# A change to a kernel

A Trainium2 kernel in raw Bass. Each change is traced through the code before it is run; then its result is given, and at the end why.

## The inputs

From the reference program:

~~~python
kernel_name = 'mk_macaron_d1_jaxref_r4_aebc8a'
_drawn_inputs = setup_inputs
def setup_inputs(seed: int=0):
    np.random.seed(seed)
    _w = jnp.asarray
    def _L0_attn_setup():
        import jax, jax.numpy as jnp
        import numpy as np
        NUM_HEADS = 16
        LN_EPS = 1e-05
        FEAT_EPS = 0.0001
        key = jax.random.key(seed)
        ks = jax.random.split(key, 4)
        B, L, D = (2, 512, 256)
        scale = 0.02
        return {'x': jax.random.normal(ks[0], (B, L, D), dtype=jnp.float32), 'Wqkv': jax.random.normal(ks[1], (3 * D, D), dtype=jnp.float32) * scale, 'bqkv': jnp.zeros((3 * D,), dtype=jnp.float32), 'Wout': jax.random.normal(ks[2], (D, D), dtype=jnp.float32) * scale, 'bout': jnp.zeros((D,), dtype=jnp.float32), 'gamma': jnp.ones((D,), dtype=jnp.float32), 'beta': jnp.zeros((D,), dtype=jnp.float32)}
    _L0_attn_in = _L0_attn_setup()
    def _L0_ffn_setup():
        import jax, jax.numpy as jnp
        import numpy as np
        BLOCK = 16
        _GRID = jnp.array([0.0, 0.5, 1.0, 1.5, 2.0, 3.0, 4.0, 6.0], dtype=jnp.float32)
        _MID = jnp.array([0.25, 0.75, 1.25, 1.75, 2.5, 3.5, 5.0], dtype=jnp.float32)
        def fp4_quant_dequant(x):
            shape = x.shape
            xb = x.reshape(shape[:-1] + (shape[-1] // BLOCK, BLOCK))
            scale = jnp.max(jnp.abs(xb), axis=-1, keepdims=True) / 6.0
            scale = jnp.maximum(scale, jnp.float32(1e-12))
            xn = xb / scale
            idx = jnp.searchsorted(_MID, jnp.abs(xn))
            q = _GRID[idx] * jnp.sign(xn) * scale
            return q.reshape(shape)
        def fp4_linear(x, w):
            xq = fp4_quant_dequant(x)
            wq = fp4_quant_dequant(w)
            return jnp.einsum('bsk,nk->bsn', xq, wq)
        key = jax.random.key(seed)
        k1, k2, k3, k4 = jax.random.split(key, 4)
        H, I = (256, 704)
        x = jax.random.normal(k1, (4, 1024, H), dtype=jnp.float32)
        w_gate = jax.random.normal(k2, (I, H), dtype=jnp.float32) * 0.02
        w_up = jax.random.normal(k3, (I, H), dtype=jnp.float32) * 0.02
        w_down = jax.random.normal(k4, (H, I), dtype=jnp.float32) * 0.02
        return {'x': x, 'w_gate': w_gate, 'w_up': w_up, 'w_down': w_down}
    _L0_ffn_in = _L0_ffn_setup()
    _d = {'L0_attn_x': _L0_attn_in['x'], 'L0_attn_Wqkv': _L0_attn_in['Wqkv'], 'L0_attn_bqkv': _L0_attn_in['bqkv'], 'L0_attn_Wout': _L0_attn_in['Wout'], 'L0_attn_bout': _L0_attn_in['bout'], 'L0_attn_gamma': _L0_attn_in['gamma'], 'L0_attn_beta': _L0_attn_in['beta'], 'L0_ffn_w_gate': _L0_ffn_in['w_gate'], 'L0_ffn_w_up': _L0_ffn_in['w_up'], 'L0_ffn_w_down': _L0_ffn_in['w_down']}
    _x0 = _d['L0_attn_x']
    _d['L0_attn_x'] = jax.random.normal(jax.random.fold_in(jax.random.key(seed), 1), (16, 1024, 256), dtype=_x0.dtype)
    del _x0
    return _d
def setup_inputs(seed=0):
    import zlib
    import numpy as np
    out = dict(_drawn_inputs(seed))
    spreads = {'L0_attn_bqkv': (0.0, 0.1),
     'L0_attn_bout': (0.0, 0.1),
     'L0_attn_gamma': (1.0, 0.2),
     'L0_attn_beta': (0.0, 0.1)}
    factors = {'L0_ffn_w_gate': 3.281, 'L0_ffn_w_up': 3.259, 'L0_ffn_w_down': 3.286}
    for name, (base, spread) in spreads.items():
        noise = np.random.default_rng([zlib.crc32(name.encode()), seed]).standard_normal(out[name].shape)
        drawn = base * np.exp(spread * noise) if base else spread * noise
        out[name] = jnp.asarray(drawn.astype(out[name].dtype))
    for name, factor in factors.items():
        out[name] = (out[name] * factor).astype(out[name].dtype)
    return out
~~~

## The kernel

This version passes the check below. Parts that the changes do not touch are left out, as marked.

~~~python
from contextlib import ExitStack
import concourse.bass as bass
from concourse import mybir
F32 = mybir.dt.float32
F16 = mybir.dt.float16
BF16 = mybir.dt.bfloat16
I16 = mybir.dt.int16
I32 = mybir.dt.int32
ALU = mybir.AluOpType
ACT = mybir.ActivationFunctionType
AXX = mybir.AxisListType.X
RMAX = bass.bass_isa.ReduceOp.max
P = 128
D = 256
DC = D // P
INNER = 704
WP = 88
WT = INNER // WP
BLK = 16
XB = D // BLK
HB = INNER // BLK
HEADS, E = 16, 16
LN_EPS = 1e-5
FEAT_EPS = 1e-4
# ... lines 25 to 32 left out
HLC = HL // P
HIC = -(-INNER // P)
# ... lines 35 to 41 left out
def column(ap, t):
    return ap[:, bass.ds(t, 1)]
def valid(t, n):
    return not isinstance(t, int) or 0 <= t < n
# ... lines 46 to 57 left out
def macaron(nc, x, wqkv, bqkv, wout, bout, gamma, beta, wg, wu, wd, out):
    B, L, _ = x.shape
    N = B * L // P
# ... lines 61 to 63 left out
    with ExitStack() as whole:
        def sem(name):
            return whole.enter_context(nc.semaphore(name))
        def sbuf(name, shape, dt=F32, scope=whole):
            return scope.enter_context(nc.sbuf_tensor(name, shape, dt))
        x_sb = sbuf("x_sb", [P, N, D])
# ... lines 70 to 73 left out
        unscale = sbuf("unscale", [P, 4])
        ident = sbuf("ident", [P, P])
        ident16 = sbuf("ident16", [P, P], F16)
        minus_half = sbuf("minus_half", [P, 1])
# ... lines 78 to 82 left out
        attn_added = sem("attn_added")
        ffn_sems = {n: sem("ffn_" + n) for n in FFN_SEMS}
        for half in range(2):
# ... lines 86 to 90 left out
def prepare_ffn(nc, sem, sbuf, x_sb, wg, wu, wd, wgu_hi, wgu_lo, wd_hi, wd_lo, unscale, ident, ident16, minus_half, eps, minus_one, offsets):
    NG = WT * XB
    ND = DC * HB
    with ExitStack() as scope:
        def sb(name, shape, dt=F32):
            return sbuf(name, shape, dt, scope)
        names = ("gate", "up", "down")
        rows = (WP, WP, P)
# ... lines 99 to 101 left out
        scale = [sb(f"scale_{n}", [r, b]) for n, r, b in zip(names, rows, nblk)]
# ... lines 103 to 118 left out
        ps = scope.enter_context(nc.psum_tensor("ps_prep", [P, 4, 1024], F16))
# ... lines 120 to 152 left out
            def then(ins):
                nonlocal n_step
                n_step += 1
                ins.then_inc(step, 1)
                dve.wait_ge(step, n_step)
# ... lines 158 to 193 left out
        def _(pe):
            pe.wait_ge(ident_done, 4)
            for s, (w, width, src, _) in enumerate(sets):
# ... lines 197 to 199 left out
                for j, a in enumerate(src):
                    last = nc.tensor.transpose(ps[:, s % 4, j * width:(j + 1) * width], a, ident16[:width, :width])
                last.then_inc(t_done, 1)
        @block.scalar
        def _(act):
            for w in range(3):
                act.wait_ge(val_ready, w + 1)
                if w < 2:
                    last = nc.scalar.activation(hi[w], value(w), ACT.Copy)
                else:
                    for a in (0, INNER):
                        last = nc.scalar.activation(hi[2][:, :, a:a + INNER], value(w), ACT.Copy)
# ... lines 212 to 224 left out
X_AHEAD = 4
W = INNER + D
def ffn(nc, S, sbuf, N, half, x_sb, x_t, out_t, wgu_hi, wgu_lo, wd_hi, wd_lo, unscale, minus_half, eps, minus_one, offsets,
        x_loaded, attn_added, stored):
    base, round_base = half * N, half * (N + X_AHEAD)
    AHEAD, BEHIND = 6, 6
    with ExitStack() as scope:
        def sb(name, shape, dt=F32):
            return sbuf(f"ffn{half}_{name}", shape, dt, scope)
        def pair(name, shape, dt=F32):
            return [sb(f"{name}{j}", shape, dt) for j in range(2)]
        def psum(name, shape, dt=F32):
            return scope.enter_context(nc.psum_tensor(f"ffn{half}_{name}", shape, dt))
# ... lines 238 to 242 left out
        scale = pair("scale", [P, W // BLK])
        y = sb("y", [P, W])
        quarter = sb("quarter", [P, W], I16)
        odd = sb("odd", [P, W], F16)
# ... lines 247 to 261 left out
        def ready(eng, name, t, k=1, per=1):
            eng.wait_ge(S[name], (t + base) * per + k)
        def freed(eng, name, t, bufs, per=1):
            before = t + base - bufs + 1
            if not (isinstance(before, int) and before <= 0):
                eng.wait_ge(S[name], before * per)
        def turned(eng, name, t, par):
            eng.wait_ge(S[name + ("_even", "_odd")[par]], (t + base - par) * 8 + 16)
# ... lines 270 to 274 left out
        def round_freed(eng, name, r, bufs):
            before = r + X_AHEAD + round_base - bufs + 1
# ... lines 277 to 285 left out
        def _(sp):
# ... lines 287 to 291 left out
            def step(i, par):
                tx, th, tl, to = i + 2, i - 2, i + 14, i - 6
# ... lines 294 to 316 left out
        def _(dve):
            def step(i, par):
                oth = 1 - par
                th, tx, ta = i, i + X_AHEAD, i - 4
# ... lines 321 to 336 left out
                    nc.vector.tensor_scalar(scale[par][:, at], amax[:, at], 1.0 / (6.0 * HALF_MIN), MIN_SCALE / HALF_MIN, ALU.mult, ALU.max).then_inc(S["scale"], 1)
# ... lines 338 to 349 left out
                if back:
# ... lines 351 to 355 left out
                    nc.vector.tensor_scalar(q[oth][:, back].bitcast(I16), odd[:, back].bitcast(I16), TO_CODE, TO_CODE, ALU.add, ALU.subtract).then_inc(S["q"], 1)
# ... lines 357 to 360 left out
                if valid(tx, N):
                    ready(dve, "x_scale_hi", tx)
                    nc.vector.tensor_tensor(x_scale_lo[par][:], scale[par][:, HB:], x_scale_hi[par][:], ALU.subtract).then_inc(S["x_scale_lo"], 1)
                if valid(th - 1, N):
                    ready(dve, "h_scale_hi", th - 1)
                    nc.vector.scalar_tensor_tensor(h_scale_lo[oth][:], scale[oth][:, 0:HB], h_rpow2[oth][:], h_scale_hi[oth][:], ALU.mult, ALU.subtract).then_inc(S["h_scale_lo"], 1)
# ... lines 367 to 370 left out
                if valid(th, N):
                    ready(dve, "h_pow2", th)
                    nc.vector.tensor_scalar(h_rpow2[par][:].bitcast(I32), h_pow2[par][:].bitcast(I32), -1.0, RPOW2_BITS, ALU.mult, ALU.add).then_inc(S["h_rpow2"], 1)
            pipeline(dve, step, N, AHEAD, BEHIND)
        @block.gpsimd
        def _(pool):
            def step(i, par):
                th, tx, ts = i - 2, i + 2, i + 5
                oth = 1 - par
                if valid(ts, N):
                    ready(pool, "var", ts)
                    freed(pool, "xn", ts, 2)
                    nc.gpsimd.tensor_tensor(rstd[oth][:], var[oth][:], eps[:], ALU.add).then_inc(S["var_eps"], 1)
                    ready(pool, "var_eps", ts)
                    nc.gpsimd.tensor_tensor(rstd[oth][:], rstd[oth][:], minus_half[:], ALU.pow).then_inc(S["rstd"], 1)
# ... lines 386 to 404 left out
        def _(act):
            def step(i, par):
                oth = 1 - par
                tg, ts, tm, tn = i, i - 1, i + 6, i + 5
                back = in_round(i - 1)
                if valid(tg, N):
                    ready(act, "gate_done", tg)
                    freed(act, "h", tg, 1)
                    nc.scalar.activation(silu[:], ps_gu[par][:, 0:INNER], ACT.Silu, scale=unscale[:, 0:1]).then_inc(S["silu"], 1)
                if back:
                    round_ready(act, "y", i - 1)
                    round_freed(act, "odd", i - 1, 1)
                    nc.scalar.activation(quarter[:, back], y[:, back], ACT.Identity, bias=offsets[:, 0:1], scale=4.0 / HALF_MIN).then_inc(S["quarter"], 1)
                if valid(tm, N):
                    if half == 0:
                        act.wait_ge(x_loaded, (tm + 1) * 16)
                    else:
                        act.wait_ge(attn_added, tm + 1)
                    freed(act, "shift", tm, 2)
                    nc.scalar.activation(scaled_x[:], x_sb[:, tm, :], ACT.Copy, scale=-1.0 / (16.0 * D), accum_out=neg_mean[par][:]).then_inc(S["neg_mean"], 1)
# ... lines 425 to 427 left out
                if valid(ts, N):
                    ready(act, "h_rpow2", ts)
                    freed(act, "h_split", ts, 2)
                    nc.scalar.activation(h_scale_hi[oth][:], scale[oth][:, 0:HB], ACT.Copy, scale=h_rpow2[oth][:]).then_inc(S["h_scale_hi"], 1)
                    nc.scalar.activation(column(h_unscale, ts), h_pow2[oth][:], ACT.Copy, scale=unscale[:, 2:3]).then_inc(S["h_unscale"], 1)
                if valid(tm, N):
                    nc.scalar.activation(squares[par][:], x_sb[:, tm, :], ACT.Square, bias=neg_mean[par][:], scale=1.0 / 16.0, accum_out=var[par][:]).then_inc(S["var"], 1)
# ... lines 435 to 437 left out
                if back:
                    round_ready(act, "quarter", i - 1)
                    round_freed(act, "q", i - 1, 1)
                    nc.scalar.activation(odd[:, back], quarter[:, back], ACT.Identity, bias=offsets[:, 1:2], scale=HALF_MIN / 4.0).then_inc(S["odd"], 1)
                if valid(tn, N):
                    nc.scalar.activation(hx[oth][:, INNER:], x_sb[:, tn, :], ACT.Identity, bias=shift[oth][:], scale=rstd[oth][:]).then_inc(S["xn"], 1)
            pipeline(act, step, N, AHEAD, BEHIND)
        @block.tensor
        def _(pe):
            def step(i, par):
                tg, td = i, i - 4
                if valid(tg, N):
# ... lines 450 to 452 left out
                    terms = [(c, wgu_hi, c % DC) for c in range(2 * DC)] + [(c, wgu_lo, c) for c in range(DC)]
                    for s, (a, b) in enumerate(GU_SLICES):
                        for n, (c, w, k) in enumerate(terms):
                            last = nc.tensor.matmul(ps_gu[par][:, a:b], xT[par][:, c, :], w[:, k, a:b], start=(n == 0), stop=(n == len(terms) - 1))
                        if s == 1:
                            last.then_inc(S["gate_done"], 1)
                    last.then_inc(S["up_done"], 1)
                if valid(td, N):
                    turned(pe, "hT", td, par)
                    freed(pe, "added", td, 1)
                    terms = [(c, wd_hi) for c in range(HLC)] + [(c, wd_lo) for c in range(HIC)]
                    for n, (c, w) in enumerate(terms):
                        last = nc.tensor.matmul(ps_down[:, 0:D], hT[par][:, c, :], w[:, c, :], start=(n == 0), stop=(n == len(terms) - 1))
# ... lines 466 to 472 stand in the diff
PAIRS = P // (2 * E)
VW = E + 1
def attention(nc, sem, sbuf, N, CH, x_sb, wqkv, bqkv, wout, bout, gamma, beta, ident, ident16, minus_half, minus_one, eps, ffn_added, attn_added):
    with ExitStack() as scope:
        def sb(name, shape, dt=F32, into=scope):
            return sbuf("attn_" + name, shape, dt, into)
        def pair(name, shape, dt=F32):
            return [sb(f"{name}{j}", shape, dt) for j in range(2)]
        def psum(name, shape, dt=F32, into=scope):
            return into.enter_context(nc.psum_tensor("attn_" + name, shape, dt))
        S = {n: sem("attn_" + n) for n in ATTN_SEMS}
        wqkv_hi = sb("wqkv_hi", [P, DC, 3 * D], F16)
        wqkv_lo = sb("wqkv_lo", [P, DC, 3 * D], F16)
        unscale = sb("unscale", [P, 2])
        wout_hi = sb("wout_hi", [P, DC, D], F16)
        wout_lo = sb("wout_lo", [P, DC, D], F16)
        o_scale = sb("o_scale", [P, 2])
        bqk3 = sb("bqk3", [P, 2 * D], BF16)
        one = sb("one", [P, 1])
        v_bias = sb("v_bias", [P, D])
        rows = sb("rows", [P, 3, D])
        causal = sb("causal", [P, SUB])
# ... lines 495 to 510 stand in the diff
        shift = pair("shift", [P, 1])
        xn = sb("xn", [P, D])
        x_hl = pair("x_hl", [P, 2 * D], F16)
# ... lines 514 to 525 stand in the diff
        den, rden = sb("den", [P, HEADS]), sb("rden", [P, HEADS])
        o = sb("o", [P, D])
        o_hl = pair("o_hl", [P, 2 * D], F16)
        oT = pair("oT", [P, 2 * DC, P], F16)
# ... lines 530 to 540 stand in the diff
        SET_UP = 5
        block = scope.enter_context(nc.Block())
        def ready(eng, name, t, k=1, per=1):
            eng.wait_ge(S[name], t * per + k)
        def freed(eng, name, t, bufs, per=1):
            before = t - bufs + 1
            if not (isinstance(before, int) and before <= 0):
# ... lines 548 to 554 stand in the diff
            return diag[:].rearrange("p c h -> p (c h)").unsqueeze(2).to_broadcast([P, HEADS, VW])
        def placed(eng, t, par):
            eng.wait_ge(S[("v_eo_even", "v_eo_odd")[par]], (t - par) * 32 + 64)
        def turned(eng, name, t, par):
            eng.wait_ge(S[name + ("_even", "_odd")[par]], (t - par) * 8 + 16)
        def turned_before(eng, name, t, par):
            if not (isinstance(t, int) and t < 2):
                turned(eng, name, t - 2, par)
        @block.sync
        def _(sp):
            def step(i, par):
                tx, tv, to, oth = i + 3, i + 1, i - 1, 1 - par
                even_odd = ("_even", "_odd")[oth]
                if valid(tv, N):
# ... lines 569 to 572 left out
                    for s in range(2):
                        for a in range(2):
                            sp.dma_start(v_eo[oth][half(a), s, a], v_nat[oth][half(s), a]).then_inc(S["v_eo" + even_odd], 16)
# ... lines 576 to 579 left out
                    sp.sem_inc(S["turn"], 1)
                    sp.dma_start_transpose(xT[oth][:], x_hl[oth][:]).then_inc(S["xT" + even_odd], 16)
                if valid(to, N):
                    ready(sp, "o_split", to)
                    sp.sem_inc(S["turn"], 1)
                    freed(sp, "proj_done", to, 2)
                    sp.sem_inc(S["turn"], 1)
                    sp.dma_start_transpose(oT[oth][:], o_hl[oth][:]).then_inc(S["oT" + even_odd], 16)
            sp.wait_ge(set_up, SET_UP)
            pipeline(sp, step, N, AHEAD, BEHIND, ATTN_TURN)
        @block.vector
# ... lines 591 to 638 stand in the diff
                    ready(dve, "den", tm)
                    nc.vector.reciprocal(rden[:], den[:]).then_inc(S["rden"], 1)
                    ready(dve, "rden", tm)
                    freed(dve, "o_split", tm, 1)
                    nc.vector.scalar_tensor_tensor(o[:].rearrange("p (h e) -> p h e", e=E), ps_num[:, :, 0:E], o_scale[:, 0:1],
# ... lines 644 to 651 stand in the diff
                    nc.vector.tensor_tensor(first[:], half_state(0), own_head(), ALU.mult).then_inc(S["kv_first"], 1)
                if valid(i, N) and not (isinstance(i, int) and i == N - 1):
                    freed(dve, "before", i, 1)
                    nc.vector.scalar_tensor_tensor(second[:], half_state(1), column(keep, i + 1), own_head(), ALU.mult, ALU.mult).then_inc(S["kv_second"], 1)
            dve.wait_ge(set_up, SET_UP)
            pipeline(dve, step, N, AHEAD, BEHIND, ATTN_TURN)
        @block.gpsimd
        def _(pool):
            nc.gpsimd.memset(before[0][:], 0.0).then_inc(set_up, 1)
            for j in range(2):
                nc.gpsimd.memset(v_nat[j][:], 1.0).then_inc(set_up, 1)
                nc.gpsimd.memset(v_eo[j][:], 0.0).then_inc(set_up, 1)
# ... lines 664 to 670 stand in the diff
                if valid(tn, N):
                    ready(pool, "stats", tn)
                    freed(pool, "xn", tn, 2)
                    nc.gpsimd.tensor_tensor(rstd[oth][:], mv[oth][:, 1:2], eps[:], ALU.add).then_inc(S["var"], 1)
                if valid(to, N):
                    ready(pool, "kv_first", to)
                    if not (isinstance(to, int) and to == 0):
                        pool.wait_ge(S["before"], to)
                    freed(pool, "num_done", to, 2)
                    nc.gpsimd.tensor_tensor(mid[oth][:], before[oth][:], first[:], ALU.add).then_inc(S["mid"], 1)
                if valid(i, N):
                    k = expo[par][:, DC:2 * DC, :].rearrange("p c (s t) -> p c s t", s=2)
                    nc.gpsimd.tensor_scalar(k_eo[par][:, :, :, 0, :], k, FEAT_EPS, even[:], ALU.add, ALU.mult).then_inc(S["k_even"], 1)
                    nc.gpsimd.tensor_scalar(k_eo[par][:, :, :, 1, :], k, FEAT_EPS, odd[:], ALU.add, ALU.mult).then_inc(S["k_odd"], 1)
                if valid(tn, N):
                    ready(pool, "var", tn)
                    nc.gpsimd.tensor_tensor(rstd[oth][:], rstd[oth][:], minus_half[:], ALU.pow).then_inc(S["rstd"], 1)
                if valid(tz, N):
                    ready(pool, "z_stats", tz)
                    if not (isinstance(tz, int) and tz < 2):
                        pool.wait_ge(attn_added, tz - 1)
# ... lines 692 to 705 stand in the diff
                if valid(to, N):
                    ready(pool, "o_hi", to)
                    nc.gpsimd.tensor_tensor(o_hl[oth][:, D:], o[:], o_hl[oth][:, 0:D], ALU.subtract).then_inc(S["o_split"], 1)
            pipeline(pool, step, N, AHEAD, BEHIND, ATTN_TURN)
        @block.scalar
        def _(act):
            def step(i, par):
# ... lines 713 to 736 stand in the diff
                    nc.scalar.activation(xn[:], x_sb[:, tn, :], ACT.Identity, bias=shift[oth][:], scale=rstd[oth][:]).then_inc(S["xn"], 1)
                    ready(act, "xn", tn)
                    turned_before(act, "xT", tn, oth)
                    nc.scalar.activation(x_hl[oth][:, 0:D], xn[:], ACT.Copy).then_inc(S["x_hi"], 1)
                if valid(to, N):
                    ready(act, "o_ready", to)
                    turned_before(act, "oT", to, oth)
                    nc.scalar.activation(o_hl[oth][:, 0:D], o[:], ACT.Copy).then_inc(S["o_hi"], 1)
            pipeline(act, step, N, AHEAD, BEHIND, ATTN_TURN)
        def three_terms(aT, hi, lo):
            return [(aT[:, c], w[:, c % DC]) for c, w in [(c, hi) for c in range(2 * DC)] + [(c, lo) for c in range(DC)]]
        @block.tensor
# ... lines 749 to 761 stand in the diff
                    terms = three_terms(xT[oth], wqkv_hi, wqkv_lo)
                    for col in range(2 * DC):
                        at = slice(col * P, (col + 1) * P)
                        nc.tensor.matmul(ps_qk[:, col, :], bqk3[:, at], ones3[:], start=True, stop=False)
# ... lines 766 to 774 stand in the diff
                if valid(tn, N):
                    ready(pe, "mid", tn)
                    if not (isinstance(tn, int) and tn == 0):
                        pe.wait_ge(S["before"], tn)
                    ready(pe, "q_feat", tn)
                    placed(pe, tn, oth)
                    ready(pe, "masked", tn)
                    freed(pe, "o_ready", tn, 1)
                    for c in range(DC):
# ... lines 784 to 803 stand in the diff
                    ready(pe, "v_nat", i)
                    freed(pe, "kv_first", i, 1)
                    if not (isinstance(i, int) and i == 0):
                        pe.wait_ge(S["kv_second"], i)
                    for c in range(DC):
                        for s in range(2):
                            own = v_nat[par][half(s), :, c * PAIRS:(c + 1) * PAIRS, :].rearrange("p a j w -> p j a w")
# ... lines 811 to 828 stand in the diff
        raw_qkv, raw_out = raw[:, 0:QT, :], raw[:, QT:, :]
        hi = sbuf("qkvo_hi", [P, QT + DC, D], F16, scope)
        lo = sbuf("qkvo_lo", [P, QT + DC, D], F16, scope)
        top, gtop, pow2, up2 = [sbuf("qkvo_" + n, [P, 2], F32, scope) for n in ("top", "gtop", "pow2", "up2")]
        v_top, o_up, o_down = [sbuf("qkvo_" + n, [P, 1], F32, scope) for n in ("v_top", "o_up", "o_down")]
        bqk_rows = sbuf("bqk_rows", [3, 2 * D], F32, scope)
        spare3 = sbuf("spare3", [3, 2, 2 * D], F32, scope)
# ... lines 836 to 848 stand in the diff
        def _(sp):
            sp.dma_start(raw_qkv, wqkv.rearrange("(t p) k -> p t k", p=P)).then_inc(loaded, 16)
            sp.dma_start(raw_out, wout.rearrange("(t p) k -> p t k", p=P)).then_inc(loaded, 16)
            sp.dma_start(bqk_rows[:], bqkv[0:2 * D].unsqueeze(0).to_broadcast([3, 2 * D])).then_inc(loaded, 16)
            for a in range(2):
                of_a = bqkv[2 * D:3 * D].rearrange("(j a e) -> a j e", a=2, e=E)[a]
                sp.dma_start(v_bias[:, a * P:(a + 1) * P].rearrange("p (j e) -> p j e", e=E), of_a.unsqueeze(0).to_broadcast([P, HEADS // 2, E])).then_inc(loaded, 16)
            for j, v in enumerate((bout, gamma, beta)):
                sp.dma_start(rows[:, j, :], v.unsqueeze(0).to_broadcast([P, D])).then_inc(loaded, 16)
        @block.gpsimd
        def _(pool):
            nc.gpsimd.memset(causal_all[:], 1.0).then_inc(filled, 1)
            nc.gpsimd.memset(diag[:], 1.0).then_inc(filled, 1)
            nc.gpsimd.memset(keep[:], 1.0).then_inc(filled, 1)
            nc.gpsimd.memset(feat_eps[:], FEAT_EPS).then_inc(done, 1)
            nc.gpsimd.memset(ones3[:], 1.0).then_inc(done, 1)
            nc.gpsimd.memset(bqk3[:], 0.0).then_inc(zero_rows, 1)
            nc.gpsimd.memset(bout3[:], 0.0).then_inc(zero_rows, 1)
            nc.gpsimd.memset(one[:], 1.0).then_inc(done, 1)
            pool.wait_ge(filled, 3)
            nc.gpsimd.affine_select(out=causal_all[:], in_=causal_all[:], compare_op=ALU.is_ge, fill=0.0, base=0,
                                    pattern=[[1, P]], channel_multiplier=-1).then_inc(causal_ready, 1)
            nc.gpsimd.affine_select(out=diag[:], in_=diag[:], compare_op=ALU.is_ge, fill=0.0, base=0,
                                    pattern=[[0, DC], [-E, 2 * PAIRS]], channel_multiplier=1).then_inc(chosen, 1)
            pool.wait_ge(chosen, 1)
            nc.gpsimd.affine_select(out=diag[:], in_=diag[:], compare_op=ALU.is_ge, fill=0.0, base=E - 1,
                                    pattern=[[0, DC], [E, 2 * PAIRS]], channel_multiplier=-1).then_inc(diag_ready, 1)
            nc.gpsimd.memset(keep[:].rearrange("p (b c) -> p b c", c=CH)[:, :, 0:1], 0.0).then_inc(done, 1)
# ... lines 877 to 879 left out
        def _(dve):
            n_step = 0
            def then(ins):
                nonlocal n_step
                n_step += 1
                ins.then_inc(step, 1)
                dve.wait_ge(step, n_step)
            dve.wait_ge(loaded, 16 * LOADS)
            parts = (slice(0, QT), slice(QT, QT + DC))
            for w, at in enumerate(parts):
                last = nc.vector.tensor_reduce(top[:, w:w + 1], raw[:, at, :].rearrange("p t k -> p (t k)"), AXX, ALU.max, apply_absolute_value=True)
            last.then_inc(top_ready, 1)
            then(nc.vector.tensor_reduce(v_top[:], v_bias[:], AXX, ALU.max, apply_absolute_value=True))
            dve.wait_ge(causal_ready, 1)
            for a in range(2):
                at = slice(a * SUB, (a + 1) * SUB)
# ... lines 896 to 905 stand in the diff
            then(nc.vector.tensor_scalar(pow2[:], gtop[:], 1e-30, None, ALU.max))
            then(nc.vector.scalar_tensor_tensor(o_down[:], pow2[:, 0:1], float(D), v_top[:], ALU.mult, ALU.add))
            for p2 in (pow2, o_down):
                then(nc.vector.tensor_scalar(p2[:].bitcast(I32), p2[:].bitcast(I32), EXP_MASK, None, ALU.bitwise_and))
            then(nc.vector.reciprocal(up2[:], pow2[:]))
            then(nc.vector.reciprocal(o_up[:], o_down[:]))
            then(nc.vector.tensor_scalar(unscale[:, 0:1], pow2[:, 0:1], 1.0 / WS, None, ALU.mult))
            nc.vector.tensor_scalar(unscale[:, 1:2], pow2[:, 0:1], -1.0 / WS, None, ALU.mult).then_inc(done, 1)
            nc.vector.tensor_scalar(o_scale[:, 0:1], o_up[:], WS, None, ALU.mult).then_inc(done, 1)
            then(nc.vector.tensor_scalar(o_down[:], o_down[:], 1.0 / WS, None, ALU.mult))
# ... lines 916 to 932 left out
            for w, at in enumerate(parts):
# ... lines 934 to 936 left out
                nc.vector.tensor_tensor(l, values, h, ALU.subtract).then_inc(split_ready, 1)
        sets = []
        for w, ts in enumerate((range(QT), range(QT, QT + DC))):
# ... lines 940 to 942 left out
        def _(pe):
            for n, (w, src, _, _) in enumerate(sets):
# ... lines 945 to 947 left out
                for c in range(DC):
                    last = nc.tensor.transpose(ps16[:, n % 4, c * P:(c + 1) * P], src[:, c * P:(c + 1) * P], ident16[:])
                last.then_inc(t_done, 1)
        @block.scalar
        def _(act):
            for n, (w, _, dst, col) in enumerate(sets):
                act.wait_ge(t_done, n + 1)
                for c in range(DC):
# ... lines 956 to 959 left out
                    last = nc.scalar.activation(cols, src, ACT.Copy)
                last.then_inc(t_copied, 1)
# ... lines 962 to 979 left out
~~~

## The check

Each version is built for the chip and then run in the instruction-level simulator with its race detector on. The run must end, and the outputs must be finite and agree with the reference within bounds. A version can fail by a data race, a semaphore race, a deadlock, NaN or inf, wrong values, a read of memory that it has not written, or a refusal by the build. The simulator fills memory that was never written with NaN and refuses most reads of bytes that still belong to an earlier tile.

## Change 1, to the kernel above

~~~diff
--- before.py
+++ after.py
@@ -466,7 +466,7 @@
                     last.then_inc(S["down_done"], 1)
             pipeline(pe, step, N, AHEAD, BEHIND)
 ATTN_SEMS = ("sums", "stats", "var", "rstd", "shift", "xn", "x_hi", "x_split", "turn", "xT_even", "xT_odd", "qk_done", "relu", "exp", "feat", "k_even", "k_odd",
-             "q_feat", "q_rows", "v_done", "v_nat", "v_eo_even", "v_eo_odd", "kT_done", "k_nat", "scores_done", "masked", "kv_done", "kv_first", "kv_second",
+             "q_feat", "v_done", "v_nat", "v_eo_even", "v_eo_odd", "kT_done", "k_nat", "scores_done", "masked", "kv_done", "kv_first", "kv_second",
              "mid", "before", "num_done", "den", "rden", "o_ready", "o_hi", "o_split", "oT_even", "oT_odd", "proj_done",
              "z_sums", "z_stats", "z_var", "z_rstd", "z_gamma", "x_beta")
 SUB = P // 2
@@ -495,16 +495,14 @@
         diag = sb("diag", [P, DC, 2 * PAIRS])
         even = sb("even", [P, 1])
         odd = sb("odd", [P, 1])
-        of_pair = sb("of_pair", [P, 2])
-        of_pair_eps = sb("of_pair_eps", [P, 2])
         z_eps = sb("z_eps", [P, 1])
         ones3 = sb("ones3", [P, P], BF16)
         bout3 = sb("bout3", [P, D], BF16)
         feat_eps = sb("feat_eps", [P, 1])
         keep = sb("keep", [P, N])
         prepare_attention(nc, sem, sbuf, N, CH, wqkv, bqkv, wout, bout, gamma, beta, ident, ident16, wqkv_hi, wqkv_lo, unscale, wout_hi, wout_lo, o_scale, bqk3, one,
-                          v_bias, rows, causal, diag, even, odd, of_pair, of_pair_eps, z_eps, ones3, bout3, feat_eps, keep)
-        AHEAD, BEHIND = 4, 4
+                          v_bias, rows, causal, diag, even, odd, z_eps, ones3, bout3, feat_eps, keep)
+        AHEAD, BEHIND = 4, 5
         bn6 = sb("bn6", [P, 6])
         mv = pair("mv", [P, 2])
         rstd = pair("rstd", [P, 1])
@@ -514,12 +512,11 @@
         xT = pair("xT", [P, 2 * DC, P], F16)
         expo = pair("expo", [P, 2 * DC, P])
         q_feat = pair("q_feat", [P, DC, P])
-        q_rows = pair("q_rows", [P, DC, 2, P])
         k_eo = pair("k_eo", [P, DC, 2, 2, SUB])
         k_nat = sb("k_nat", [P, D])
         v_nat = pair("v_nat", [P, 2, HEADS // 2, VW])
         v_eo = pair("v_eo", [P, 2, 2, HEADS // 2, VW])
-        scores = sb("scores", [P, 2, DC, 2, 2, SUB])
+        scores = sb("scores", [P, PAIRS, DC, 2, SUB])
         first, second = sb("first", [P, HEADS, VW]), sb("second", [P, HEADS, VW])
         mid = pair("mid", [P, HEADS, VW])
         before = pair("before", [P, HEADS, VW])
@@ -530,11 +527,9 @@
         z_bn6 = sb("z_bn6", [P, 6])
         z_mv = pair("z_mv", [P, 2])
         z_rstd = pair("z_rstd", [P, 1])
-        zg = sb("zg", [P, D])
-        ps_kT_v = psum("ps_kT_v", [P, 512])
+        zg = pair("zg", [P, D])
         ps_qk = psum("ps_qk", [P, 2 * DC, P])
-        ps_z = psum("ps_z", [P, 512])
-        ps_sc = psum("ps_sc", [P, 2, DC, 2, 2, SUB])
+        ps_sc = psum("ps_sc", [P, PAIRS, 2, DC * 2 * SUB])
         ps_num = psum("ps_num", [P, HEADS, VW])
         ps_kv = psum("ps_kv", [P, 2, 512])
         set_up = sem("attn_set_up")
@@ -548,7 +543,10 @@
                 eng.wait_ge(S[name], before * per)
         def half(s):
             return slice(s * SUB, (s + 1) * SUB)
-        ps_kT, ps_v = ps_kT_v[:, 0:D], ps_kT_v[:, D:2 * D]
+        def four(r):
+            return slice(r * 2 * E, (r + 1) * 2 * E)
+        ps_of_scores = ps_sc[:, :, 0, :].rearrange("p r (m q) -> p r m q", q=SUB)
+        ps_v, ps_kT, ps_z = [ps_sc[:, r, 1, :] for r in range(3)]
         def half_state(s):
             return ps_kv[:, s, 0:HEADS * VW].rearrange("p (h w) -> p h w", w=VW)
         def own_head():
@@ -591,48 +589,48 @@
         def _(dve):
             def step(i, par):
                 oth = 1 - par
-                ts, tf, tm, tz, ta = i + 4, i + 1, i - 1, i - 3, i - 4
-                if valid(tz, N):
-                    ready(dve, "proj_done", tz)
-                    freed(dve, "z_stats", tz, 1)
-                    freed(dve, "z_rstd", tz, 2)
-                    nc.vector.bn_stats(z_bn6[:], ps_z[:, 0:D]).then_inc(S["z_sums"], 1)
+                ts, tf, tm, tz, ta = i + 4, i + 1, i - 1, i - 3, i - 5
                 if valid(ts, N):
                     dve.wait_ge(ffn_added, ts + 1)
                     freed(dve, "stats", ts, 1)
                     freed(dve, "shift", ts, 2)
                     nc.vector.bn_stats(bn6[:], x_sb[:, ts, :]).then_inc(S["sums"], 1)
-                if valid(tz, N):
-                    ready(dve, "z_sums", tz)
                 if valid(ta, N):
                     ready(dve, "x_beta", ta)
                     ready(dve, "z_rstd", ta)
                     ready(dve, "z_gamma", ta)
-                    nc.vector.scalar_tensor_tensor(x_sb[:, ta, :], zg[:], z_rstd[par][:], x_sb[:, ta, :], ALU.mult, ALU.add).then_inc(attn_added, 1)
-                if valid(tz, N):
-                    nc.vector.bn_aggr(z_mv[oth][:], z_bn6[:]).then_inc(S["z_stats"], 1)
+                    nc.vector.scalar_tensor_tensor(x_sb[:, ta, :], zg[oth][:], z_rstd[oth][:], x_sb[:, ta, :], ALU.mult, ALU.add).then_inc(attn_added, 1)
                 if valid(ts, N):
                     ready(dve, "sums", ts)
+                    nc.vector.bn_aggr(mv[par][:], bn6[:]).then_inc(S["stats"], 1)
+                if valid(i, N) and not (isinstance(i, int) and i == 0):
+                    ready(dve, "mid", tm)
+                    ready(dve, "kv_second", tm)
+                    freed(dve, "num_done", i, 2)
+                    nc.vector.scalar_tensor_tensor(before[par][:], mid[oth][:], column(keep, i), second[:], ALU.mult, ALU.add).then_inc(S["before"], 1)
+                if valid(tz, N):
+                    ready(dve, "proj_done", tz)
+                    freed(dve, "z_stats", tz, 1)
+                    freed(dve, "z_rstd", tz, 2)
+                    nc.vector.bn_stats(z_bn6[:], ps_z).then_inc(S["z_sums"], 1)
+                if valid(tf, N):
+                    ready(dve, "exp", tf)
+                    nc.vector.scalar_tensor_tensor(expo[oth][:], ps_qk[:], unscale[:, 0:1], expo[oth][:], ALU.mult, ALU.max).then_inc(S["feat"], 1)
+                if valid(tz, N):
+                    ready(dve, "z_sums", tz)
                 if valid(tf, N):
                     ready(dve, "v_done", tf)
                     freed(dve, "kv_done", tf, 2)
                     if not (isinstance(tf, int) and tf < 2):
                         placed(dve, tf - 2, oth)
+                if valid(tz, N):
+                    nc.vector.bn_aggr(z_mv[oth][:], z_bn6[:]).then_inc(S["z_stats"], 1)
+                if valid(tf, N):
                     nc.vector.scalar_tensor_tensor(v_nat[oth][:].rearrange("p a j w -> p (a j) w")[:, :, 0:E], blocks(ps_v), unscale[:, 0:1], blocks(v_bias[:]),
                                                    ALU.mult, ALU.add).then_inc(S["v_nat"], 1)
-                if valid(ts, N):
-                    nc.vector.bn_aggr(mv[par][:], bn6[:]).then_inc(S["stats"], 1)
                 if valid(tz, N):
                     ready(dve, "z_stats", tz)
-                    nc.vector.scalar_tensor_tensor(zg[:], ps_z[:, 0:D], z_mv[oth][:, 0:1], rows[:, 1, :], ALU.subtract, ALU.mult).then_inc(S["z_gamma"], 1)
-                if valid(i, N) and not (isinstance(i, int) and i == 0):
-                    ready(dve, "mid", tm)
-                    ready(dve, "kv_second", tm)
-                    freed(dve, "num_done", i, 2)
-                    nc.vector.scalar_tensor_tensor(before[par][:], mid[oth][:], column(keep, i), second[:], ALU.mult, ALU.add).then_inc(S["before"], 1)
-                if valid(tf, N):
-                    ready(dve, "exp", tf)
-                    nc.vector.scalar_tensor_tensor(expo[oth][:], ps_qk[:], unscale[:, 0:1], expo[oth][:], ALU.mult, ALU.max).then_inc(S["feat"], 1)
+                    nc.vector.scalar_tensor_tensor(zg[oth][:], ps_z, z_mv[oth][:, 0:1], rows[:, 1, :], ALU.subtract, ALU.mult).then_inc(S["z_gamma"], 1)
                 if valid(tm, N):
                     ready(dve, "num_done", tm)
                     nc.vector.tensor_scalar(den[:], ps_num[:, :, E], 4.0 * FEAT_EPS, None, ALU.add).then_inc(S["den"], 1)
@@ -644,8 +642,8 @@
                                                    rden[:].unsqueeze(2).to_broadcast([P, HEADS, E]), ALU.mult, ALU.mult).then_inc(S["o_ready"], 1)
                 if valid(i, N):
                     ready(dve, "scores_done", i)
-                    nc.vector.tensor_tensor(scores[:].rearrange("p g c s j q -> p (g c s j) q"), ps_sc[:].rearrange("p g c s j q -> p (g c s j) q"),
-                                            causal[:].unsqueeze(1).to_broadcast([P, 4 * PAIRS, SUB]), ALU.mult).then_inc(S["masked"], 1)
+                    nc.vector.tensor_tensor(scores[:].rearrange("p r c s q -> p r (c s) q"), ps_of_scores,
+                                            causal[:].unsqueeze(1).unsqueeze(1).to_broadcast([P, PAIRS, DC * 2, SUB]), ALU.mult).then_inc(S["masked"], 1)
                 if valid(i, N):
                     ready(dve, "kv_done", i)
                     freed(dve, "mid", i, 1)
@@ -664,7 +662,7 @@
             pool.wait_ge(set_up, SET_UP)
             def step(i, par):
                 oth = 1 - par
-                tn, tb, to, tz = i + 3, i - 2, i - 1, i - 3
+                tn, tb, to, tz = i + 3, i - 2, i - 1, i - 4
                 if valid(i, N):
                     ready(pool, "feat", i)
                     freed(pool, "scores_done", i, 2)
@@ -692,14 +690,14 @@
                 if valid(tn, N):
                     ready(pool, "rstd", tn)
                 if valid(tz, N):
-                    nc.gpsimd.tensor_tensor(z_rstd[oth][:], z_mv[oth][:, 1:2], z_eps[:], ALU.add).then_inc(S["z_var"], 1)
+                    nc.gpsimd.tensor_tensor(z_rstd[par][:], z_mv[par][:, 1:2], z_eps[:], ALU.add).then_inc(S["z_var"], 1)
                 if valid(tn, N):
                     nc.gpsimd.tensor_scalar(shift[oth][:], mv[oth][:, 0:1], -1.0, rstd[oth][:], ALU.mult, ALU.mult).then_inc(S["shift"], 1)
                 if valid(tb, N):
                     nc.gpsimd.tensor_tensor(x_sb[:, tb, :], x_sb[:, tb, :], rows[:, 2, :], ALU.add).then_inc(S["x_beta"], 1)
                 if valid(tz, N):
                     ready(pool, "z_var", tz)
-                    nc.gpsimd.tensor_tensor(z_rstd[oth][:], z_rstd[oth][:], minus_half[:], ALU.pow).then_inc(S["z_rstd"], 1)
+                    nc.gpsimd.tensor_tensor(z_rstd[par][:], z_rstd[par][:], minus_half[:], ALU.pow).then_inc(S["z_rstd"], 1)
                 if valid(tn, N):
                     ready(pool, "x_hi", tn)
                     nc.gpsimd.tensor_tensor(x_hl[oth][:, D:], xn[:], x_hl[oth][:, 0:D], ALU.subtract).then_inc(S["x_split"], 1)
@@ -713,24 +711,21 @@
                 oth = 1 - par
                 tn, tf, to = i + 3, i + 1, i - 1
                 if valid(i, N):
-                    ready(act, "kT_done", i)
-                    freed(act, "kv_done", i, 1)
-                    nc.scalar.activation(k_nat[:], ps_kT, ACT.Identity, bias=feat_eps[:]).then_inc(S["k_nat"], 1)
-                if valid(i, N):
                     ready(act, "feat", i)
                     freed(act, "num_done", i, 2)
                     nc.scalar.activation(q_feat[par][:], expo[par][:, 0:DC, :], ACT.Identity, bias=feat_eps[:]).then_inc(S["q_feat"], 1)
-                    for j in range(2):
-                        last = nc.scalar.activation(q_rows[par][:, :, j, :], expo[par][:, 0:DC, :], ACT.Identity, bias=of_pair_eps[:, j:j + 1], scale=of_pair[:, j:j + 1])
-                    last.then_inc(S["q_rows"], 1)
                 if valid(tf, N):
                     ready(act, "qk_done", tf)
-                    freed(act, "q_rows", tf, 2)
+                    freed(act, "q_feat", tf, 2)
                     freed(act, "k_odd", tf, 2)
                     freed(act, "kT_done", tf, 2)
                     nc.scalar.activation(expo[oth][:], ps_qk[:], ACT.Relu, bias=one[:], scale=unscale[:, 1:2]).then_inc(S["relu"], 1)
                     ready(act, "relu", tf)
                     nc.scalar.activation(expo[oth][:], expo[oth][:], ACT.Exp, scale=-1.0).then_inc(S["exp"], 1)
+                if valid(i, N):
+                    ready(act, "kT_done", i)
+                    freed(act, "kv_done", i, 1)
+                    nc.scalar.activation(k_nat[:], ps_kT, ACT.Identity, bias=feat_eps[:]).then_inc(S["k_nat"], 1)
                 if valid(tn, N):
                     ready(act, "shift", tn)
                     freed(act, "x_split", tn, 1)
@@ -749,13 +744,7 @@
         def _(pe):
             def step(i, par):
                 oth = 1 - par
-                tf, tn, to = i + 1, i - 1, i - 2
-                if valid(i, N):
-                    ready(pe, "feat", i)
-                    ready(pe, "v_nat", i)
-                    for c in range(DC):
-                        last = nc.tensor.transpose(ps_kT[:, c * P:(c + 1) * P], expo[par][:, DC + c, :], ident[:])
-                    last.then_inc(S["kT_done"], 1)
+                tf, tn, to = i + 1, i - 1, i - 3
                 if valid(tf, N):
                     turned(pe, "xT", tf, oth)
                     freed(pe, "feat", tf, 1)
@@ -766,9 +755,22 @@
                         for n, (aT, w) in enumerate(terms):
                             last = nc.tensor.matmul(ps_qk[:, col, :], w[:, at], aT, start=False, stop=(n == len(terms) - 1))
                     last.then_inc(S["qk_done"], 1)
+                if valid(i, N):
+                    ready(pe, "feat", i)
+                    freed(pe, "masked", i, 1)
+                    for c in range(DC):
+                        last = nc.tensor.transpose(ps_kT[:, c * P:(c + 1) * P], expo[par][:, DC + c, :], ident[:])
+                    last.then_inc(S["kT_done"], 1)
+                if valid(to, N):
+                    turned(pe, "oT", to, oth)
+                    if not valid(i, N):
+                        pe.wait_ge(S["masked"], N)
+                    nc.tensor.matmul(ps_z, ones3[:], bout3[:], start=True, stop=False)
+                    z_terms = three_terms(oT[oth], wout_hi, wout_lo)
+                    for n, (aT, w) in enumerate(z_terms):
+                        last = nc.tensor.matmul(ps_z, aT, w, start=False, stop=(n == len(z_terms) - 1))
+                    last.then_inc(S["proj_done"], 1)
                 if valid(tf, N):
-                    if valid(i, N):
-                        ready(pe, "k_nat", i)
                     for n, (aT, w) in enumerate(terms):
                         last = nc.tensor.matmul(ps_v, aT, w[:, 2 * D:3 * D], start=(n == 0), stop=(n == len(terms) - 1))
                     last.then_inc(S["v_done"], 1)
@@ -784,20 +786,26 @@
                         for s, st in enumerate((before, mid)):
                             nc.tensor.matmul(ps_num[half(s), c * 2 * PAIRS:(c + 1) * 2 * PAIRS, :], q_feat[oth][:, c, half(s)], st[oth][:, c * 2 * PAIRS:(c + 1) * 2 * PAIRS, :],
                                              start=True, stop=False, skip_group_check=True)
-                        for j in range(PAIRS):
-                            h = 2 * (c * PAIRS + j)
+                        for r in range(PAIRS):
+                            h = 2 * (c * PAIRS + r)
                             for s in range(2):
-                                last = nc.tensor.matmul(ps_num[half(s), h:h + 2, :], scores[:, j // 2, c, s, j % 2, :], v_eo[oth][:, s, :, c * PAIRS + j, :],
-                                                        start=False, stop=(j == PAIRS - 1), skip_group_check=True)
+                                last = nc.tensor.matmul(ps_num[half(s), h:h + 2, :], scores[:, r, c, s, :], v_eo[oth][:, s, :, c * PAIRS + r, :],
+                                                        start=False, stop=(r == PAIRS - 1), skip_group_check=True)
                     last.then_inc(S["num_done"], 1)
                 if valid(i, N):
                     ready(pe, "k_odd", i)
-                    ready(pe, "q_rows", i)
-                    freed(pe, "masked", i, 1)
+                    ready(pe, "q_feat", i)
+                    ready(pe, "k_nat", i)
+                    if valid(tf, N):
+                        ready(pe, "v_nat", tf)
+                    if valid(to, N):
+                        ready(pe, "z_gamma", to)
                     for c in range(DC):
                         for s in range(2):
-                            for g in range(2):
-                                last = nc.tensor.matmul(ps_sc[:, g, c, s], k_eo[par][half(g), c, s], q_rows[par][half(g), c, :, half(s)], start=True, stop=True)
+                            for a in range(2):
+                                for r in range(PAIRS):
+                                    last = nc.tensor.matmul(ps_sc[half(a), r, 0, (c * 2 + s) * SUB:(c * 2 + s + 1) * SUB], k_eo[par][four(r), c, s, a], q_feat[par][four(r), c, half(s)],
+                                                            start=True, stop=True)
                     last.then_inc(S["scores_done"], 1)
                 if valid(i, N):
                     ready(pe, "k_nat", i)
@@ -811,18 +819,10 @@
                             last = nc.tensor.matmul(half_state(s)[:, c * 2 * PAIRS:(c + 1) * 2 * PAIRS, :].rearrange("p (j a) w -> p j a w", a=2),
                                                     k_nat[half(s), c * P:(c + 1) * P], own, start=True, stop=True)
                     last.then_inc(S["kv_done"], 1)
-                if valid(to, N):
-                    turned(pe, "oT", to, par)
-                    freed(pe, "z_gamma", to, 1)
-                    nc.tensor.matmul(ps_z[:, 0:D], ones3[:], bout3[:], start=True, stop=False)
-                    terms = three_terms(oT[par], wout_hi, wout_lo)
-                    for n, (aT, w) in enumerate(terms):
-                        last = nc.tensor.matmul(ps_z[:, 0:D], aT, w, start=False, stop=(n == len(terms) - 1))
-                    last.then_inc(S["proj_done"], 1)
             pe.wait_ge(set_up, SET_UP)
             pipeline(pe, step, N, AHEAD, BEHIND, ATTN_TURN)
 def prepare_attention(nc, sem, sbuf, N, CH, wqkv, bqkv, wout, bout, gamma, beta, ident, ident16, wqkv_hi, wqkv_lo, unscale, wout_hi, wout_lo, o_scale, bqk3, one,
-                      v_bias, rows, causal, diag, even, odd, of_pair, of_pair_eps, z_eps, ones3, bout3, feat_eps, keep):
+                      v_bias, rows, causal, diag, even, odd, z_eps, ones3, bout3, feat_eps, keep):
     QT = 3 * DC
     with ExitStack() as scope:
         raw = sbuf("raw_qkvo", [P, QT + DC, D], F32, scope)
@@ -836,13 +836,12 @@
         part3 = sbuf("part3", [3, 2, 2 * D], BF16, scope)
         z_up, qk_up = sbuf("z_up", [P, 1], F32, scope), sbuf("qk_up", [P, 1], F32, scope)
         causal_all = sbuf("causal_all", [P, P], F32, scope)
-        in_pair = sbuf("in_pair", [P, PAIRS], F32, scope)
         ps16 = scope.enter_context(nc.psum_tensor("ps_prep2_16", [P, 4, 1024], F16))
         step, top_ready, gtop_ready, split_ready = sem("qkv_step"), sem("qkv_top"), sem("qkv_gtop"), sem("qkv_split")
         loaded, filled, chosen, done = sem("attn_w_loaded"), sem("attn_filled"), sem("attn_chosen"), sem("attn_consts")
         t_done, t_copied, diag_ready, even_ready = sem("attn_w_T"), sem("attn_w_copied"), sem("attn_diag"), sem("attn_even")
         zero_rows = sem("attn_zero_rows")
-        causal_ready, pair_ready = sem("attn_causal"), sem("attn_pairs")
+        causal_ready = sem("attn_causal")
         LOADS = 8
         block = scope.enter_context(nc.Block())
         @block.sync
@@ -896,10 +895,6 @@
                 nc.vector.tensor_copy(causal[at], causal_all[at, at]).then_inc(done, 1)
             dve.wait_ge(diag_ready, 1)
             nc.vector.tensor_reduce(even[:], diag[:].rearrange("p c (j a) -> p c a j", a=2)[:, 0, 0, :], AXX, ALU.max).then_inc(even_ready, 1)
-            nc.vector.tensor_reduce(in_pair[:], diag[:, 0, :].rearrange("p (j a) -> p j a", a=2), AXX, ALU.max).then_inc(pair_ready, 1)
-            dve.wait_ge(pair_ready, 1)
-            then(nc.vector.tensor_tensor(of_pair[:], in_pair[:, 0:2], in_pair[:, 2:4], ALU.add))
-            nc.vector.tensor_scalar(of_pair_eps[:], of_pair[:], FEAT_EPS, None, ALU.mult).then_inc(done, 1)
             dve.wait_ge(even_ready, 1)
             nc.vector.tensor_scalar(odd[:], even[:], -1.0, 1.0, ALU.mult, ALU.add).then_inc(done, 1)
             dve.wait_ge(gtop_ready, 1)
~~~

### Trace

**Step 1. Hunks in order.**
- ATTN_SEMS drops `q_rows`.
- Buffers: `of_pair`, `of_pair_eps` and `q_rows` go. BEHIND becomes 5, `scores` becomes [P, PAIRS, DC, 2, SUB] and `zg` a pair.
- PSUM: `ps_kT_v` and `ps_z` go. `ps_sc` becomes [P, 4, 2, 256], with views `ps_of_scores`, `ps_v`, `ps_kT`, `ps_z`.
- Vector: order changed; `ta` = i-5; `zg[oth]`, `z_rstd[oth]`; the mask uses the new view.
- Pool: `tz` = i-4; z_rstd and z_mv use [par].
- Scalar: `q_rows` removed, `k_nat` moved after the exp, `freed` on `q_feat`.
- Tensor: `to` = i-3; kT moved after qk; the projection moved up; scores in 32-row pieces; new waits on v_nat and z_gamma; the old projection and its waits removed.
- prepare_attention: `in_pair` and `of_pair` code removed.

**Step 2. PSUM space and shared banks.** `ps_sc` takes 4·2·256·4 = 8192 B, 4 banks. `ps_qk` takes 2048 B (1), `ps_num` 16·17·4 = 1088 B (1) and `ps_kv` 4096 B (2). The sum is 8 banks. Before, it was 1+1+1+2+1+2 = 8. Bank r of `ps_sc` holds scores in its first 1 KiB. The second KiB holds v (r=0), kT (r=1) and z (r=2), so each needs ordering against the scores of its bank.

**Step 3. Do the new score operands compute the same product?** `k_eo[par][four(r), c, s, a]` is [32, 64], `q_feat[par][four(r), c, half(s)]` is [32, 64], and the output lands on partitions `half(a)`. Rows 32r to 32r+31 of chunk c are the two heads of pair r. The even/odd mask in `k_eo` selects one head per a. Formerly `of_pair` zeroed the other pair in a 64-row contraction; now the rows are simply not read. The values match, and the later `scores[:, r, c, s, :]` meets `v_eo` at `c * PAIRS + r`, head h = 2(c·4+r). Row starts 0/32/64/96 and output starts 0/64 are legal tile positions. Each row tile has its own bank, which the Trainium skill's PSUM page requires of different row tiles running together.

**Step 4. Do score `start=True` flags destroy an open group?** The same page says a first matmul clears bits over the bank and written quadrants. In step i, the tensor engine finishes kT, z and v (`stop` on each last term) before scores, and matmuls keep program order there. No group is open across a score matmul.

**Step 5. Bank orders in a middle trip, i = 20.**
- kT(20) writes bank 1. `freed(pe, "masked", i, 1)` waits masked ≥ 20, so the mask read of tile 19 is over. The k_nat(19) read was awaited in trip 19.
- z(17) writes bank 2. The mask read is covered by the same wait. The readers of z(16) are covered by trip 19's `ready(pe, "z_gamma", to)`, with to = 16.
- v(21) writes bank 0. v_nat(20) was awaited in trip 19 by `ready(pe, "v_nat", tf)`.
- scores(20) write all four banks after k_nat(20), v_nat(21) and z_gamma(17).

The middle trips are ordered.

**Step 6. Do these waits deadlock?** In trip 20 the vector engine needs proj_done(17), exp(21) and v_done(21), all of which the tensor engine can supply before its scores(20). exp(21) needs qk_done(21), which comes first in the trip. k_nat(20) follows exp on the scalar queue and needs kT_done(20), issued before scores. `before` needs mid(19) and kv_second(19), earlier work. No cycle appears.

**Step 7. First trips.** At i = -1 only tf = 0 is valid: v(0) is written with nothing earlier. At i = 0, masked ≥ 0 is skipped by `freed`. At i = 3, to = 0 writes z first; masked ≥ 3 holds already. Nothing is read unwritten.

**Step 8. Rotating buffers.** `zg[oth]` for i-3 overwrites tile i-5, whose reader stands earlier in the same vector step, ahead of the `bn_aggr` of i-3 whose `z_stats` the overwrite awaits. `z_rstd[par]` for i-4 is rewritten after `attn_added` ≥ tz-1, covering tile tz-2. `q_feat[par]` is now also read by scores(i-2), which precede num(i-2) on the tensor queue; `freed(act, "num_done", i, 2)` covers both. `expo` keeps waits for its three readers.

**Step 9. Last trips: what replaces the removed `freed(pe, "z_gamma", to, 1)`?** N = 16·1024/128 = 128. The new wait `ready(pe, "z_gamma", to)` sits under `if valid(i, N)`.
- Trip 127: waits z_gamma(124).
- Trip 128: to = 125; z(125) is written safely. The scores block is skipped, so z_gamma(125) is never awaited.
- Trip 129: to = 126; waits are `turned(pe, "oT", 126, …)` and `pe.wait_ge(S["masked"], N)`, then z(126) is written into the same `ps_z`.

The question is whether another wait carries the vector reads of z(125). Those reads, `bn_stats(z_bn6[:], ps_z)` and the `zg[oth]` one, are in vector step 128.

**Step 10. Every path into trip 129's write.**
- masked = 128 comes from vector step 127.
- oT(126) is issued in sync step 127 after o_split(126), o_hi(126) and o_ready(126); o_ready(126) is vector step 127. Its proj_done wait needs only tiles through 124.
- num(127), in tensor trip 128, waits mid(127), before ≥ 127, q_feat(127), v_eo(127), masked(127) and o_ready ≥ 127, that is tile 126. All depend on vector step 127 or earlier. mid(127) is made by pool step 128, before any pool wait for z_stats(125), which belongs to step 129.

None reaches the z reads of vector step 128. The same recurs at trip 130: oT(127) depends on o_ready(127), vector step 128, while z(126) is read in step 129. The body of `pipeline` is left out; no printed line adds an ordering per step.

**Step 11. The removed setup code.** `of_pair_eps` gave one `done` increment; any wait on `done` lies in unprinted lines and is not judged. Nothing printed reads the removed names.

**Step 12. Weighing.** The main loop is ordered by the z_gamma and masked waits, but the drain loses the z_gamma wait. From trip N+1 the tensor engine may overwrite `ps_z` while the vector engine still reads the previous tile there, in the same bank and quadrants. Actual timing might keep them apart, yet nothing orders them, so the expected first failure is a data race on `ps_z`.

Verdict before the run: it fails with a data race (chance of passing: 17 in 100).

### Result

The version failed with a data race.

~~~text
PsumBankConflict: PSUM bank conflict (core 0): PE WRITE(attn_ps_sc) and the earlier DVE READ(attn_ps_sc) both use PSUM bank 1, partitions 0-31, and nothing orders them: the earlier instruction is DVE instruction #1782 and engine PE is only synchronized with DVE instructions through #1781.
Prior Instruction I-4598 : DVE TensorScalarPtr wait:S[attn_v_done]>=1 out=[dt.float32@attn_v_nat0_set:[[272, 128], [17, 16], [1, 16]]] in=[dt.float32@attn_ps_sc_set+256:[[2048, 128], [1, 256]], dt.float32@attn_unscale_set:[[2, 128], [1, 1]], dt.float32@attn_v_bias_set:[[256, 128], [1, 256]]] op0=AluOpType.mult reverse0=False op1=AluOpType.add reverse1=False apply_transpose=False is_tensor_scalar_addr=False is_scalar_tensor_tensor=True is_tensor_tensor_scan=False negate_second_output=False  update:S[attn_v_nat]++1
Current Instruction I-6266 :  PE Matmult out=[dt.float32@attn_ps_sc_set+256:[[2048, 128], [1, 256]]] in=[dt.float16@attn_wqkv_hi_set+512:[[1536, 128], [1, 256]], dt.float16@attn_xT1_set:[[512, 128], [1, 128]]] start_tensor_calc=True stop_tensor_calc=False tile_size=(128, 128) tile_position=(0, 0) 
~~~

## Trying a fix

The prior instruction is the vector read of `ps_v` for `v_nat(0)`: output `attn_v_nat0`, wait `attn_v_done` ≥ 1. The current one is the matmul of v(1), from `attn_xT1`, into the same `attn_ps_sc+256`. Trip -1 writes v(0), but `ready(pe, "v_nat", tf)` stands under `if valid(i, N)`, so nothing there waits for v_nat(0). Trip 0 writes v(1) before its scores wait for v_nat(1). The removed `ready(pe, "v_nat", i)` before kT had covered this; step 7 missed it. The write of v(tf) needs v_nat(tf-1) at the write itself, where every trip has it. Step 9's drain is the same slip: z(126) and z(127) are written without z_gamma(125) and z_gamma(126). The projection needs its old `freed` back.

~~~diff
--- before.py
+++ after.py
@@ -766,4 +766,5 @@
                     if not valid(i, N):
                         pe.wait_ge(S["masked"], N)
+                    freed(pe, "z_gamma", to, 1)
                     nc.tensor.matmul(ps_z, ones3[:], bout3[:], start=True, stop=False)
                     z_terms = three_terms(oT[oth], wout_hi, wout_lo)
@@ -772,4 +773,5 @@
                     last.then_inc(S["proj_done"], 1)
                 if valid(tf, N):
+                    freed(pe, "v_nat", tf, 1)
                     for n, (aT, w) in enumerate(terms):
                         last = nc.tensor.matmul(ps_v, aT, w[:, 2 * D:3 * D], start=(n == 0), stop=(n == len(terms) - 1))
~~~

`freed(pe, "v_nat", tf, 1)` asks for v_nat ≥ tf: nothing for v(0), v_nat(0) before v(1). `freed(pe, "z_gamma", to, 1)` holds z(126) until z_gamma(125). Both counts come from the preceding vector step, which needs only earlier tensor work, so no cycle arises, and middle trips already hold them. No space or arithmetic changes. The remaining risk is another fault that the early stop hid, or one in left-out lines such as `pipeline`. Chance of passing: 86 in 100.

The patched version passed the check.

The pass confirms that ordering v(tf) behind v_nat(tf-1) removes the reported conflict; the patched version was not run on a chip. The patch cures the fault. The `z_gamma` line closes the drain by the code, but no run tested it alone, so no run shows that it was needed. In middle trips both counts were already awaited, so the change keeps its layout and gives up only overlap that was unsafe.

## Why change 1 failed

A PE write and an earlier DVE read of one PSUM bank and quadrant must be ordered, as the message demands and the Trainium skill's PSUM page explains. Before the change, `ready(pe, "v_nat", i)` ahead of kT protected `ps_v`, and `freed(pe, "z_gamma", to, 1)` protected `ps_z`.

That page makes such overlap a hardware error with wrong data. On a chip, v(1) comes only after 28 qk matmuls and two transposes, so actual overlap is uncertain (not run).

The trace in hindsight. Right outcome by another cause: the message names `attn_ps_sc+256`, which is `ps_v`, at the start of the pipeline, the trace `ps_z` in its drain. Steps 9 and 10 decided the forecast. Their hole holds in the printed code, with the body of `pipeline` left out: z(126) in trip 129 waits for nothing after vector step 127, while z(125) is read in step 128. The simulator stopped earlier, so no run showed that hole.

Step 12 is false: "the expected first failure is a data race on `ps_z`". The first is on `ps_v`, in trip 0. Step 7 looked at v(0) but not at v(1), whose wait belongs to the skipped trip -1 block.

To carry over. When a wait that frees a reused buffer, in PSUM or elsewhere, moves into a block guarded by a different stage index, check at both ends of the pipeline every write whose wait would stand in a trip that skips that block: here v(1) at the start, and z(126) and z(127) in the drain.
